# A change to a kernel

A Trainium2 kernel in raw Bass. Each change is traced through the code before it is run; then its result is given, and at the end why.

## The inputs

From the reference program:

~~~python
kernel_name = 'mk_decoder_preln_d2_seqx_r8_4beb38'
~~~

The reference program's inputs, by name, type and shape:

~~~text
x: float32 [4, 256, 256]
ctx_512: float32 [4, 1601, 64]
L0_attn_Wk: float32 [256, 256]
L0_attn_Wv: float32 [256, 256]
L0_attn_Wr: float32 [256, 256]
L0_attn_Wo: float32 [256, 256]
L0_attn_time_decay: float32 [16, 16]
L0_attn_time_first: float32 [16, 16]
L0_xattn_Wq: float32 [2048, 256]
L0_xattn_w_kc_q: float32 [16, 128, 192]
L0_xattn_w_kc_kv: float32 [16, 128, 64]
L0_xattn_W_qr: float32 [16, 192, 64]
L0_xattn_W_kr: float32 [16, 64, 64]
L0_xattn_Wo: float32 [256, 2048]
L0_ffn_gate_weight: float32 [8, 256]
L0_ffn_w1: float32 [8, 256, 256]
L0_ffn_w2: float32 [8, 256, 256]
L1_attn_w_qkv: float32 [3072, 256]
L1_attn_w_o: float32 [256, 2048]
L1_attn_qn_g: float32 [128]
L1_attn_qn_b: float32 [128]
L1_attn_kn_g: float32 [128]
L1_attn_kn_b: float32 [128]
L1_xattn_Wq: float32 [256, 256]
L1_xattn_Wkv_expand: float32 [512, 64]
L1_xattn_Wout: float32 [256, 256]
L1_ffn_router_w: float32 [16, 256]
L1_ffn_router_bias: float32 [16]
L1_ffn_Wu: float32 [16, 256, 128]
L1_ffn_Wg: float32 [16, 256, 128]
L1_ffn_Wd: float32 [16, 128, 256]
L1_ffn_Su: float32 [1, 256, 256]
L1_ffn_Sg: float32 [1, 256, 256]
L1_ffn_Sd: float32 [1, 256, 256]
~~~

## The kernel

This version passes the check below. Parts that the changes do not touch are left out, as marked.

~~~python
from contextlib import ExitStack
import numpy as np
import concourse.bass as bass
from concourse import mybir
P = 128
# ... lines 6 to 11 stand in the diff
LN_EPS = 1e-5
B, T, C = 4, 256, 256
NT = B * T // P
KC = C // P
HALF = 512
L = 1601
LT = (L + P - 1) // P
LREST = L - (LT - 1) * P
D = 64
H = 16
PAIRS = H // 2
# ... lines 23 to 28 stand in the diff
class PsumBanks:
    def __init__(self, psum, filled, emptied):
        self.psum, self.filled_sem, self.emptied_sem = psum, filled, emptied
        self.jobs, self.order, self.count = {}, [], {e: 0 for e in emptied}
        self.taken = {e: 0 for e in emptied}
    def claim(self, key, by):
        assert key not in self.jobs, key
        self.count[by] += 1
        self.jobs[key] = (len(self.order), by, self.count[by])
        self.order.append(key)
# ... lines 39 to 45 left out
    def filled(self, key):
        return self.filled_sem, self.jobs[key][0] + 1
    def emptied(self, key):
        _, by, n = self.jobs[key]
        return self.emptied_sem[by], n
    def take(self, key, by):
        self.taken[by] += 1
        assert self.jobs[key][1:] == (by, self.taken[by]), (key, self.jobs[key], self.taken)
        return self.bank(key)
def decoder(nc, x, ctx_512, L0_attn_Wk, L0_attn_Wv, L0_attn_Wr, L0_attn_Wo, L0_attn_time_decay, L0_attn_time_first,
# ... lines 56 to 60 left out
    with ExitStack() as ctx:
# ... lines 62 to 64 left out
        def sem(name):
            return ctx.enter_context(nc.semaphore(name))
        X = sb("X", [P, NT, C])
# ... lines 68 to 75 left out
        def at(name, offset, shape, dt=F32):
            size = int(np.prod(shape[1:])) * 4
            assert offset + size <= room, (name, offset + size, room)
            return nc.alloc_sbuf_tensor_at(name, shape, dt, offset=arena + offset)
        HN_AT, HT_AT = at("HN", 168192, [P, NT, C]), at("HT", 176384, [P, KC, NT * P])
        HN_3, HT_3 = at("HN_3", 126976, [P, NT, C]), at("HT_3", 135168, [P, KC, NT * P])
        HN, HT = [HN_AT] * 6, [HT_AT] * 6
        HN[2], HT[2] = HN_3, HT_3
# ... lines 84 to 132 left out
        CTX = at("CTX", 151744, [P, PAIRS, B * T])
        g_nat = at("g_nat", 34816, [E0, C])
        g_T = at("g_T", 35840, [P, KC, E0])
        f_w1 = at("f_w1", 0, [P, E0, KC, C])
        f_w2 = at("f_w2", 16384, [P, E0, KC, C])
# ... lines 138 to 140 left out
        f_e = at("f_e", 39424, [P, NT, E1])
        f_b = at("f_b", 40448, [P, NT, E1])
        f_v = at("f_v", 41472, [P, NT, E1])
        f_oh = at("f_oh", 42496, [P, NT, E1])
        f_oh2 = at("f_oh2", 43520, [P, NT, E1])
# ... lines 146 to 164 stand in the diff
        a_mu = at("a_mu", 194816, [P, KC, 20])
        a_ss = at("a_ss", 194976, [P, 4, 4])
        a_gc = at("a_gc", 195072, [P, 2, 2, P])
        a_gs = at("a_gs", 197120, [P, 2, 2, P])
# ... lines 169 to 176 left out
        s_maskb = at("s_maskb", 165632, [P, P], BF16)
        s_identb = at("s_identb", 166144, [P, P], BF16)
        s_mx = at("s_mx", 166656, [P, 3, 4])
        s_nb = at("s_nb", 166720, [P, 3, 4])
# ... lines 181 to 201 stand in the diff
        m_rw = at("m_rw", 163840, [E1, C])
        m_rT = at("m_rT", 164864, [P, KC, E1])
        m_rb = at("m_rb", 164992, [P, E1])
        m_su = at("m_su", 104416, [P, 2, HALF])
# ... lines 206 to 208 left out
        m_wh = at("m_wh", 112672, [P, 3, 3, C], F32R)
        m_wl = at("m_wl", 121888, [P, 3, 3, C], F32R)
        m_HTh = at("m_HTh", 131104, [P, KC, B * T], F32R)
        m_HTl = at("m_HTl", 139296, [P, KC, B * T], F32R)
        filled = sem("bank_filled")
        emptied = {"act": sem("bank_emptied_by_act"), "dve": sem("bank_emptied_by_dve")}
        banks = PsumBanks(PS, filled, emptied)
# ... lines 216 to 225 left out
        moe0_loaded = sem("moe0_weights_loaded")
        gqa_loaded = sem("gqa_weights_loaded")
        gqa_bcast = sem("gqa_tables_loaded")
        masks_loaded = sem("masks_loaded")
        lat_loaded = sem("latent_weights_loaded")
        km_ready = sem("masked_keys_ready")
        v_cleared = sem("padded_values_cleared")
        wo_padded = sem("latent_output_weights_padded")
# ... lines 234 to 242 stand in the diff
        w_low = sem("expert_weights_low_parts")
        h_high = sem("hidden_high_parts")
        h_low = sem("hidden_low_parts")
        stored = sem("output_stored")
# ... lines 247 to 252 left out
        dve_step = sem("dve_step")
# ... lines 254 to 282 left out
        e_shift = sem("logits_shifted")
        e_exp = sem("logits_exponentiated")
# ... lines 285 to 306 left out
        def keys_due(g):
            u, c = divmod(g, CHUNKS)
            b, q = divmod(u - 2, PAIRS)
            return (b + 1, q) if c == 0 and 0 <= q < 4 and 0 <= b < B - 1 else None
# ... lines 311 to 315 left out
        def plain_bank(n):
            return 2 + 2 * (n % 2)
        def key_block(g, j):
            u, c = divmod(g, CHUNKS)
# ... lines 320 to 325 stand in the diff
        def expert(w, e):
            return w[:, e, :] if len(w.shape) == 3 else w[:, e, :, :].rearrange("p k i -> p (k i)")
        A_UNITS = [(b, g, st) for b in range(B) for g in range(HKV) for st in range(2)]
        Y_UNITS = [(b, ct, hg, st) for ct in range(KC) for b in range(B) for hg in range(2) for st in range(2)]
        ctx.enter_context(nc.allow_non_contiguous_dma(reason="small strided loads"))
        block = ctx.enter_context(nc.Block())
        def ended(eng, n):
            eng.drain().then_inc(phase_ended, 1)
            eng.wait_ge(phase_ended, 4 * (n + 1))
        @block.tensor
        def _(pe):
            def begin(key, by):
                ps = banks.claim(key, by)
                if banks.earlier(key) is not None:
                    pe.wait_ge(*banks.emptied(banks.earlier(key)))
                return ps
            def mm(o, a, b, start=True, stop=True, **kw):
                return nc.tensor.matmul(o, a, b, start=start, stop=stop, **kw)
            def turn(key, by, parts):
                ps = begin(key, by)
                c = 0
                for a in parts:
                    r, w = a.shape
                    last = nc.tensor.transpose(ps[0:w, c:c + r], a, ident[0:r, 0:r])
                    c += r
                last.then_inc(filled, 1)
# ... lines 352 to 366 left out
            def split_product(o, parts):
                for i, (ah, al, bh, bl) in enumerate(parts):
                    mm(o, ah, bh, i == 0, False)
                    mm(o, ah, bl, False, False)
                    last = mm(o, al, bh, False, i == len(parts) - 1)
                return last
# ... lines 373 to 429 left out
            def z_jobs(n):
                p, half = n // 2, n % 2
                pe.wait_ge(w1_split, p + 1)
                for j in range(3):
                    ps = begin(("z", p, half, j), "dve")
                    wh, wl = (w[:, :, j * P:(j + 1) * P] for w in z_w[p])
# ... lines 436 to 487 left out
            def turned_scores(g):
# ... lines 489 to 493 left out
                for j in blocks_of(g):
# ... lines 495 to 501 left out
                    mm(ps, KL[b % 2][0:68, lt * P:lt * P + w], QM[u % 2][0:68, :], False, True).then_inc(st_full, 1)
# ... lines 503 to 550 left out
            pe.wait_ge(moe0_loaded, 16 * 5)
            turn(("gT", 0), "act", [g_nat[:, 0:P]])
            turn(("gT", 1), "act", [g_nat[:, P:C]])
            pe.wait_ge(*banks.emptied(("gT", 1)))
            def logits0():
                ps = begin("logits0", "dve")
                for t in range(NT):
                    for kc in range(KC):
                        last = mm(ps[:, t * E0:(t + 1) * E0], HT[2][:, kc, t * P:(t + 1) * P], g_T[:, kc, :], kc == 0, kc == KC - 1)
                last.then_inc(filled, 1)
            def rank0():
                pe.wait_ge(mask_ready, NT - 1)
# ... lines 563 to 607 stand in the diff
                t, g = n // 6, n % 6
                ps = begin(("qkv", t, g), "dve" if g < 5 else "act")
                for kc in range(KC):
                    last = mm(ps, HT[3][:, kc, t * P:(t + 1) * P], a_wT[:, kc, g * HALF:(g + 1) * HALF], kc == 0, kc == 1)
                last.then_inc(filled, 1)
            def qk_turn(n):
                pe.wait_ge(qk_ready, n + 1)
                turn(("qkT", n), "act", [a_m1[:, n % 6, i * P:(i + 1) * P] for i in range(4)])
# ... lines 616 to 662 left out
            def latents():
                pe.wait_ge(lat_loaded, 16 * (4 + B))
# ... lines 665 to 668 left out
                for ct in range(KC):
                    for g in range(2):
                        pe.wait_ge(*banks.emptied(("ylat", g)))
                        ps = begin(("yk", ct, g), "act")
                        mm(ps, y_kvT[:, ct * P:(ct + 1) * P], y_latT[:, 2 * g:2 * g + 2, :]).then_inc(filled, 1)
# ... lines 674 to 732 left out
            def up1(key, by, i, n):
                e, cols = n // 2, slice(n % 2 * HALF, (n % 2 + 1) * HALF)
# ... lines 735 to 761 left out
        def _(act):
            steps = [0]
            def link(ins):
                steps[0] += 1
                ins.then_inc(act_step, 1)
                act.wait_ge(act_step, steps[0])
            def copy_out(key, dst, src=None):
                ps = banks.take(key, "act")
                act.wait_ge(*banks.filled(key))
                nc.scalar.activation(dst, src(ps) if src else ps, ACT.Copy).then_inc(emptied["act"], 1)
            def deviations(k, g):
                act.wait_ge(var_ready, 2 * k + g + 1)
                nc.scalar.activation(rstd[:, 4 * g:4 * g + 4], rstd[:, 4 * g:4 * g + 4], ACT.Sqrt).then_inc(std_ready, 1)
# ... lines 775 to 787 left out
            nc.scalar.activation(r_dec[:, :], r_dec[:, :], ACT.Exp, scale=-1.0).then_inc(decay_exp, 1)
            link(nc.scalar.activation(r_tf[:, :], r_tf[:, :], ACT.Exp))
            ht_out(0)
            for ct in range(KC):
                for half in range(2):
                    cols = slice(half * HALF, (half + 1) * HALF)
                    act.wait_ge(*banks.emptied(("kvr", 0, ct, half)))
                    nc.scalar.activation(r_w[:, ct, cols], r_w[:, ct, cols], ACT.Exp).then_inc(w_exp, 1)
            for ct in range(KC):
                for half in range(2):
                    cols = slice(half * HALF, (half + 1) * HALF)
                    ps = banks.take(("kvr", 2, ct, half), "act")
                    act.wait_ge(*banks.filled(("kvr", 2, ct, half)))
                    nc.scalar.activation(r_sig[:, ct, cols], ps, ACT.Sigmoid).then_inc(emptied["act"], 1)
# ... lines 802 to 806 left out
            for g in range(2):
                for kc in range(KC):
                    act.wait_ge(*banks.filled(("ht", 1, g, kc)))
                    nc.scalar.activation(z_HTh[:, g, kc, :], banks.bank(("ht", 1, g, kc)), ACT.Copy).then_inc(x_high1, 1)
# ... lines 811 to 814 left out
            nc.scalar.activation(*wqr_half(1), ACT.Copy).then_inc(wqr_shift, 1)
# ... lines 816 to 820 left out
            for n in range(2 * PAIRS):
                p, half = n // 2, n % 2
                act.wait_ge(*banks.filled(("q", p, half)))
                for s in range(2):
                    rows = slice(s * D, (s + 1) * D)
                    src = banks.bank(("q", p, half))[rows, :].rearrange("p (b t) -> p b t", b=2)
                    nc.scalar.activation(QALL[rows, p, 2 * half:2 * half + 2, s, :], src, ACT.Copy).then_inc(q_high, 1)
            ended(act, 2)
            def keys(b, q):
                act.wait_ge(kt_full, 4 * b + q + 1)
                w = min(HALF, L - q * HALF)
                nc.scalar.activation(KH[b % 2][:, q * HALF:q * HALF + w], key_bank(b, q)[:, 0:w], ACT.Copy).then_inc(kh_ready, 1)
            def weights(g):
# ... lines 834 to 841 left out
                for j in blocks_of(g):
                    k = key_block(g, j)
                    act.wait_ge(st_full, k + 1)
                    nc.scalar.activation(PW[c][0:rows, j * HALF:(j + 1) * HALF],
                                         PS[0:rows, k % 2 * 512:(k % 2 + 1) * 512], ACT.Exp).then_inc(p_ready, 1)
            def context_out(u):
                b, p = divmod(u, PAIRS)
                act.wait_ge(ctx_part, CHUNKS * (u + 1))
                nc.scalar.activation(CTX[:, p, b * T:(b + 1) * T], CTX_BANK[u % 2][:, 0:T], ACT.Copy).then_inc(ctx_read, 1)
# ... lines 851 to 861 left out
                        keys(*keys_due(g))
            ended(act, 3)
            turned_norm(2)
# ... lines 865 to 907 stand in the diff
                t, g = n // 5, n % 5
                copy_out(("qkT", n), QKT[:, 4 * g:4 * g + 4, t * P:(t + 1) * P])
            def scaled(n):
                act.wait_ge(hinv_ready, n + 1)
                act.wait_ge(m_sum, n + 1)
                for h in range(4):
                    m1 = a_m1[:, n % 6, h * P:(h + 1) * P]
                    ins = nc.scalar.activation(m1, m1, ACT.Copy, scale=a_ss[:, n % 4, h:h + 1])
# ... lines 916 to 978 left out
            for half in range(2):
                for kc in range(KC):
                    cols = slice(half * HALF, (half + 1) * HALF)
                    nc.scalar.activation(m_HTh[:, kc, cols], HT[5][:, kc, cols], ACT.Copy).then_inc(x_high, 1)
            def weights_high(e):
                if e >= 3:
                    act.wait_ge(*banks.filled(("d1", 2 * e - 5, 1)))
                for i, w in enumerate((m_wu, m_wg, m_wd)):
                    nc.scalar.activation(m_wh[:, e % 3, i, :], expert(w, e), ACT.Copy).then_inc(w_high, 1)
            def hidden_high(n):
# ... lines 989 to 991 left out
                nc.scalar.activation(m_hh[:, n % 3, :], m_h[:, n % 3, :], ACT.Copy).then_inc(h_high, 1)
            act.wait_ge(moe1_loaded, 16 * 11)
            weights_high(0)
            for n in range(2 * E1X + 1):
# ... lines 996 to 1004 left out
                if n == 0:
                    act.wait_ge(e_shift, 2)
                    nc.scalar.activation(f_e[:, :, :], f_e[:, :, :], ACT.Exp).then_inc(e_exp, 1)
# ... lines 1008 to 1011 left out
        def _(dve):
            steps = [0]
            def link(ins):
                steps[0] += 1
                ins.then_inc(dve_step, 1)
                dve.wait_ge(dve_step, steps[0])
            V = nc.vector
            def copy_out(key, dst, src=None):
                ps = banks.take(key, "dve")
                dve.wait_ge(*banks.filled(key))
                V.tensor_copy(dst, src(ps) if src else ps).then_inc(emptied["dve"], 1)
            def normalise(k, g, before=None):
                tiles = range(4 * g, 4 * g + 4)
                for t in tiles:
                    if before is not None:
                        before(t)
                    V.bn_stats(stats[:, t, :], X[:, t, :]).then_inc(dve_step, 1)
                steps[0] += 4
                for t in tiles:
                    dve.wait_ge(dve_step, steps[0] - 3 + t - 4 * g)
                    V.bn_aggr(mv[:, t, :], stats[:, t, :]).then_inc(dve_step, 1)
                steps[0] += 4
                dve.wait_ge(dve_step, steps[0])
                r = rstd[:, 4 * g:4 * g + 4]
                V.tensor_scalar(r, mv[:, 4 * g:4 * g + 4, 1], LN_EPS, None, ALU.add).then_inc(var_ready, 1)
                dve.wait_ge(std_ready, 2 * k + g + 1)
                link(V.reciprocal(r, r))
                for t in tiles:
                    V.tensor_scalar(HN[k][:, t, :], X[:, t, :], mv[:, t, 0:1], rstd[:, t:t + 1],
                                    ALU.subtract, ALU.mult).then_inc(hn_ready, 1)
# ... lines 1042 to 1044 left out
            def added(tag):
                def add(t):
# ... lines 1047 to 1053 left out
            def residual(key, t):
                ps = banks.take(key, "dve")
                dve.wait_ge(*banks.filled(key))
                V.tensor_tensor(X[:, t, :], X[:, t, :], ps[:, 0:C], ALU.add).then_inc(emptied["dve"], 1)
# ... lines 1058 to 1066 left out
            for ct in range(KC):
                for half in range(2):
                    cols = slice(half * HALF, (half + 1) * HALF)
                    ps = banks.take(("kvr", 0, ct, half), "dve")
                    dve.wait_ge(*banks.filled(("kvr", 0, ct, half)))
                    V.tensor_scalar(r_w[:, ct, cols], ps, -10.0, 10.0, ALU.max, ALU.min).then_inc(emptied["dve"], 1)
# ... lines 1073 to 1077 left out
                    V.tensor_tensor(r_wv[:, ct, cols], r_w[:, ct, cols], ps, ALU.mult).then_inc(emptied["dve"], 1)
# ... lines 1079 to 1082 left out
            for ct in range(KC):
# ... lines 1084 to 1087 left out
                V.tensor_tensor(r_num[:, ct, :], r_num[:, ct, :], r_sig[:, ct, :], ALU.mult).then_inc(rw_ready, 1)
            for g in range(2):
                normalise(1, g, added("ro"))
            for g in range(2):
                for kc in range(KC):
# ... lines 1093 to 1095 left out
                    V.tensor_tensor(z_HTl[:, g, kc, :], ps, z_HTh[:, g, kc, :].bitcast(F32), ALU.subtract).then_inc(emptied["dve"], 1)
# ... lines 1097 to 1112 left out
            def rotate(n):
                p, half, s = n // 2, n % 2, n % 2
                for j in range(3):
# ... lines 1116 to 1121 left out
                    V.tensor_tensor(zs[:, s, j, :], ps, sinq[:, j, :], ALU.mult).then_inc(emptied["dve"], 1)
# ... lines 1123 to 1140 left out
            def keys(b, q):
                dve.wait_ge(kh_ready, 4 * b + q + 1)
                w = min(HALF, L - q * HALF)
                cols = slice(q * HALF, q * HALF + w)
                V.tensor_tensor(KL[b % 2][0:D, cols], key_bank(b, q)[0:D, 0:w], KH[b % 2][0:D, cols].bitcast(F32),
                                ALU.subtract).then_inc(kl_ready, 1)
# ... lines 1147 to 1163 left out
            def maximum_rows(u):
# ... lines 1165 to 1167 left out
                V.tensor_tensor(QM[u % 2][64:68, :].rearrange("p (j t) -> p j t", j=4),
                                maxima_turned(u).unsqueeze(1).to_broadcast([4, 4, P]),
                                ident[0:4, 0:4].unsqueeze(2).to_broadcast([4, 4, P]), ALU.mult).then_inc(qm_ready, 1)
            def normalised(u):
# ... lines 1172 to 1176 left out
                V.tensor_tensor(out_, out_, CTX_BANK[u % 2][:, 0:T], ALU.mult).then_inc(norm_done, 1)
# ... lines 1178 to 1195 left out
            def bcast(a, n):
                return a.unsqueeze(2).to_broadcast([P, a.shape[1], n])
            def first_choice(src, E, dst, m):
                link(V.tensor_reduce(f_mx[:, m, :], src, AX, ALU.max))
                link(V.tensor_tensor(f_v[:, :, 0:E], src, bcast(f_mx[:, m, :], E), ALU.is_equal))
# ... lines 1201 to 1221 stand in the diff
            V.tensor_tensor(f_b[:, :, 0:E0], lg, bcast(f_mx[:, 0, :], E0), ALU.subtract).then_inc(e_shift, 1)
            link(V.memset(f_pre[:, 0, :], 0.0))
            for t in range(1, NT):
                dve.wait_ge(mask_ready, t - 1) if t > 1 else None
                V.tensor_tensor(f_pre[:, t, 0:E0], f_pre[:, t - 1, 0:E0], f_oh[:, t - 1, 0:E0], ALU.add).then_inc(mask_ready, 1)
            dve.wait_ge(e_exp, 1)
# ... lines 1228 to 1238 stand in the diff
                if n >= 2:
                    dve.wait_ge(*banks.emptied((key[0], n - 2, key[2])))
                for tt in range(2):
                    t = 4 * (n % 2) + 2 * key[2] + tt
                    ins = V.scalar_tensor_tensor(X[:, t, :], ps[:, tt * C:(tt + 1) * C], f_comb[:, t, e:e + 1], X[:, t, :],
                                                 ALU.mult, ALU.add)
                ins.then_inc(emptied["dve"], 1)
            def centre(kc):
                for g in range(5):
                    dve.wait_ge(*banks.emptied(("awT", kc, g)))
                for h in (0, 10):
                    qk = a_wT[:, kc, h * P:(h + 10) * P].rearrange("p (h d) -> p h d", d=P)
                    mu = a_mu[:, kc, h:h + 10]
                    link(V.tensor_reduce(mu, qk, AX, ALU.add))
# ... lines 1253 to 1273 stand in the diff
                return a.unsqueeze(1).to_broadcast([P, 4, a.shape[1]])
            def m1_of(n):
                return a_m1[:, n % 6, :].rearrange("p (h d) -> p h d", h=4)
            def parts(n):
                i, s = n % 5 // 4, n // 5 % 2
                key = ("qkv", n // 5, n % 5)
                ps = banks.take(key, "dve")
# ... lines 1281 to 1289 left out
                V.tensor_tensor(m2[:, :, 64:128], src[:, :, 0:64], table(a_gs[:, i, s, 64:128]), ALU.mult).then_inc(m_part, 1)
                V.tensor_reduce(a_ss[:, n % 4, :], a_sq[:, n % 2, :].rearrange("p (h d) -> p h d", h=4), AX,
                                ALU.add).then_inc(emptied["dve"], 1)
                dve.wait_ge(*banks.emptied(key))
                V.tensor_scalar(a_ss[:, n % 4, :], a_ss[:, n % 4, :], 1.0 / P, LN_EPS, ALU.mult, ALU.add).then_inc(hvar_ready, 1)
# ... lines 1295 to 1305 left out
            def softmax_units(tag, units, base_n, scale, after):
                for k in range(len(units) + 4):
                    if k < len(units):
# ... lines 1309 to 1316 left out
                        V.tensor_scalar(s_nb[:, k % 3, :], s_mx[:, k % 3, :], -scale, None, ALU.mult).then_inc(sh_ready, 1)
# ... lines 1318 to 1340 left out
            for half in range(2):
                for kc in range(KC):
                    cols = slice(half * HALF, (half + 1) * HALF)
                    dve.wait_ge(x_high, KC * half + kc + 1)
                    V.tensor_tensor(m_HTl[:, kc, cols], HT[5][:, kc, cols], m_HTh[:, kc, cols].bitcast(F32),
                                    ALU.subtract).then_inc(x_low, 1)
            dve.wait_ge(moe1_loaded, 16 * 11)
            def hidden(n):
# ... lines 1349 to 1354 left out
                V.tensor_tensor(m_h[:, n % 3, :], m_su[:, n % 2, :], ps, ALU.mult).then_inc(emptied["dve"], 1)
# ... lines 1356 to 1358 left out
            V.tensor_tensor(f_e[:, :, :], f_l[:, :, :], bcast(f_mx[:, 0, :], E1), ALU.subtract).then_inc(e_shift, 1)
# ... lines 1360 to 1365 left out
            dve.wait_ge(e_exp, 2)
# ... lines 1367 to 1379 left out
        def _(pool):
            G = nc.gpsimd
            steps = [0]
            def link(ins):
                steps[0] += 1
                ins.then_inc(pool_step, 1)
                pool.wait_ge(pool_step, steps[0])
            link(G.memset(r_ones[:, :], 1.0))
            G.memset(ones[:, :], 1.0).then_inc(ones_set, 1)
            G.memset(KVR[:, :, LT - 1, :], 0.0).then_inc(kv_cleared, 1)
            pool.wait_ge(kv_loaded, 16 * (2 * B + 2))
# ... lines 1391 to 1396 left out
            pool.drain().then_inc(kv_roped, 1)
            ended(pool, 0)
            G.memset(W2[:, :, :, :], 0.0).then_inc(w2_cleared, 1)
            def split(p):
                w = W1[:, :, 3 * P * p:3 * P * (p + 1)]
                link(G.tensor_copy(z_w[p][0][:, :, :], w))
                G.tensor_tensor(z_w[p][1][:, :, :], w, z_w[p][0][:, :, :].bitcast(F32), ALU.subtract).then_inc(w1_split, 1)
# ... lines 1404 to 1406 left out
            def doubled(b):
                for s in range(2):
                    G.tensor_copy(DUP[:, :, s * D:(s + 1) * D], KVR[:, b, :, :]).then_inc(dup_ready, 1)
# ... lines 1410 to 1419 left out
            pool.drain().then_inc(rows_set, 1)
            def added_up(u):
                for i in range(5):
# ... lines 1423 to 1427 left out
                    G.tensor_tensor(ACC[:, :], PW[0][:, :] if i == 0 else ACC[:, :], PW[i + 1][:, :], ALU.add).then_inc(acc_step, 1)
# ... lines 1429 to 1431 left out
                G.tensor_tensor(WS[u % 2][:, :], ACC[:, 0:HALF], ACC[:, HALF:2 * HALF], ALU.add).then_inc(acc_step, 1)
                pool.wait_ge(acc_step, ADDS * u + 6)
                pool.wait_ge(p_ready, LT * (u + 1))
                G.tensor_tensor(WS[u % 2][0:LREST, :], WS[u % 2][0:LREST, :], PW[6][0:LREST, :], ALU.add).then_inc(acc_step, 1)
# ... lines 1436 to 1443 left out
            def head_tables(i, s):
                pool.wait_ge(gqa_bcast, 16 * 6)
                gain, bias = a_gb[:, 2 * i, :], a_gb[:, 2 * i + 1, :]
                link(G.tensor_tensor(a_gc[:, i, s, :], a_cos[:, s, :], gain, ALU.mult))
                link(G.tensor_tensor(a_gs[:, i, s, 0:64], a_sin[:, s, 0:64], gain[:, 64:128], ALU.mult))
                link(G.tensor_tensor(a_gs[:, i, s, 64:128], a_sin[:, s, 64:128], gain[:, 0:64], ALU.mult))
                link(G.tensor_tensor(a_bt[:, i, s, :], a_cos[:, s, :], bias, ALU.mult))
                link(G.tensor_tensor(a_tmp[:, s, 0:64], a_sin[:, s, 0:64], bias[:, 64:128], ALU.mult))
# ... lines 1452 to 1463 stand in the diff
                G.tensor_tensor(a_m1[:, n % 6, :], a_m1[:, n % 6, :], a_m2[:, n % 2, :], ALU.add).then_inc(m_sum, 1)
            def biased(n):
                i, s = n % 5 // 4, n // 5 % 2
                m1 = a_m1[:, n % 6, :].rearrange("p (h d) -> p h d", h=4)
                pool.wait_ge(m_scaled, n + 1)
                G.tensor_tensor(m1, m1, a_bt[:, i, s, :].unsqueeze(1).to_broadcast([P, 4, P]), ALU.add).then_inc(qk_ready, 1)
# ... lines 1470 to 1475 left out
            G.memset(y_v[:, :, :, :, :], 0.0).then_inc(v_cleared, 1)
# ... lines 1477 to 1500 left out
            for ot in range(KC):
                G.tensor_copy(y_wop[:, ot, :, 0:16], y_wo[:, ot, :].rearrange("p (h d) -> p h d", h=H)).then_inc(wo_padded, 1)
            ended(pool, 8)
            pool.wait_ge(moe1_loaded, 16 * 11)
            def weights_low(e):
                for i, w in enumerate((m_wu, m_wg, m_wd)):
                    pool.wait_ge(w_high, 3 * e + i + 1)
                    G.tensor_tensor(m_wl[:, e % 3, i, :], expert(w, e), m_wh[:, e % 3, i, :].bitcast(F32),
                                    ALU.subtract).then_inc(w_low, 1)
            weights_low(0)
            for n in range(2 * E1X):
# ... lines 1512 to 1514 left out
                G.tensor_tensor(m_hl[:, n % 3, :], m_h[:, n % 3, :], m_hh[:, n % 3, :].bitcast(F32), ALU.subtract).then_inc(h_low, 1)
            ended(pool, 9)
        @block.sync
        def _(sp):
# ... lines 1519 to 1521 left out
            for t in range(NT):
                sp.dma_start(X[:, t, :], xv[t]).then_inc(x_loaded[t // 4], 16)
# ... lines 1524 to 1554 left out
            for u in range(UNITS):
# ... lines 1556 to 1558 left out
                for h in range(2):
                    sp.dma_start(QM[u % 2][0:D, h * T:(h + 1) * T].bitcast(F32),
                                 QALL[h * D:(h + 1) * D, p, b, h, :].bitcast(F32)).then_inc(qh_moved[u % 2], 16)
            sp.wait_ge(phase_ended, 4 * 4)
            sp.dma_start(g_nat[:, :], L0_ffn_gate_weight).then_inc(moe0_loaded, 16)
            sp.dma_start(f_rev[:, :, :], rev_c).then_inc(moe0_loaded, 16)
            sp.dma_start(f_tri[:, :], tri_c).then_inc(moe0_loaded, 16)
            sp.dma_start(f_w1[:, :, :, :], L0_ffn_w1.rearrange("e (k p) i -> p e k i", p=P)).then_inc(moe0_loaded, 16)
            sp.dma_start(f_w2[:, :, :, :], L0_ffn_w2.rearrange("e (k p) i -> p e k i", p=P)).then_inc(moe0_loaded, 16)
            sp.dma_start(a_nat[:, :, :], L1_attn_w_qkv.rearrange("(o p) c -> p o c", p=P)).then_inc(gqa_loaded, 16)
            sp.dma_start(a_wo[:, :, :], L1_attn_w_o.rearrange("(o p) k -> p o k", p=P)).then_inc(gqa_loaded, 16)
            sp.wait_ge(phase_ended, 4 * 5)
            sp.dma_start(a_cos[:, :, :], cos1_c).then_inc(gqa_bcast, 16)
# ... lines 1572 to 1577 stand in the diff
            sp.dma_start(y_wq[:, :, :], L1_xattn_Wq.rearrange("(o p) i -> p o i", p=P)).then_inc(lat_loaded, 16)
            sp.dma_start(y_wo[:, :, :], L1_xattn_Wout.rearrange("(o p) i -> p o i", p=P)).then_inc(lat_loaded, 16)
            sp.dma_start(y_wkv[:, :, :], L1_xattn_Wkv_expand.rearrange("(o p) i -> p o i", p=P)).then_inc(lat_loaded, 16)
            for b in range(B):
                sp.dma_start(y_lat[:, 2 * b:2 * b + 2, :], ctx_512[b, 0:T, :].rearrange("(t p) d -> p t d", p=P)).then_inc(lat_loaded, 16)
            sp.dma_start(y_hm[:, :], hmask_c).then_inc(lat_loaded, 16)
            sp.wait_ge(km_ready, 2 * KC * B)
# ... lines 1585 to 1588 left out
            for it in range(2):
                sp.dma_start(m_wg[:, E1 + it, :, :], L1_ffn_Sg[0, :, it * P:(it + 1) * P].rearrange("(k p) i -> p k i", p=P)).then_inc(moe1_loaded, 16)
# ... lines 1591 to 1593 left out
            for it in range(2):
                sp.dma_start(m_wu[:, E1 + it, :, :], L1_ffn_Su[0, :, it * P:(it + 1) * P].rearrange("(k p) i -> p k i", p=P)).then_inc(moe1_loaded, 16)
            sp.dma_start(f_rev[:, :, :], rev_c).then_inc(moe1_loaded, 16)
            sp.wait_ge(phase_ended, 4 * 10)
            for t in range(NT):
                sp.dma_start(ov[t], X[:, t, :]).then_inc(stored, 16)
# ... lines 1600 to 1608 left out
    half = QW // 2
# ... lines 1610 to 1635 left out
def kernel(**inputs):
# ... lines 1637 to 1643 left out
    for name in _INS + _CONSTS:
        a = _np.ascontiguousarray(inputs[name] if name in inputs else consts[name])
        arrays[f"in_{name}_dram"] = a
        args.append(nc.dram_tensor(f"in_{name}_dram", a.shape, _mybir.dt.from_np(a.dtype), kind="ExternalInput").ap())
    for i, (shape, dtype) in enumerate(_OUTS):
        dt = _mybir.dt.from_np(_np.dtype(dtype))
        args.append(nc.dram_tensor(f"out_{i}_dram", shape, dt, kind="ExternalOutput").ap())
# ... lines 1651 to 1654 left out
~~~

## The check

Each version is built for the chip and then run in the instruction-level simulator with its race detector on. The run must end, and the outputs must be finite and agree with the reference within bounds. A version can fail by a data race, a semaphore race, a deadlock, NaN or inf, wrong values, a read of memory that it has not written, or a refusal by the build. The simulator fills memory that was never written with NaN and refuses most reads of bytes that still belong to an earlier tile.

## Change 1, to the kernel above

~~~diff
--- before.py
+++ after.py
@@ -6,6 +6,8 @@
 F32 = mybir.dt.float32
 F32R = mybir.dt.float32r
 BF16 = mybir.dt.bfloat16
+U32 = mybir.dt.uint32
+IndirectOffsetOnAxis = bass.IndirectOffsetOnAxis
 ALU = mybir.AluOpType
 ACT = mybir.ActivationFunctionType
 AX = mybir.AxisListType.X
@@ -23,6 +25,7 @@
 QW = 192
 E0, E1 = 8, 16
 CAP0 = 160
+SLOTS0 = E0 * CAP0
 E1X = E1 + 2
 HKV = 4
 NEG = -1e30
@@ -146,19 +149,22 @@
         f_pre = at("f_pre", 44544, [P, NT, E1])
         f_mx = at("f_mx", 45568, [P, 4, NT])
         f_comb = at("f_comb", 45824, [P, NT, E1X])
-        f_h = at("f_h", 47104, [P, 3, KC, HALF])
-        f_w1l, f_w2l = (at(f"f_w{i + 1}l", 16384 * i, [P, E0, KC, C], F32R) for i in range(2))
-        f_hl = at("f_hl", 47104, [P, 3, KC, HALF], F32R)
-        f_hh = at("f_hh", 126976, [P, 3, KC, HALF], F32R)
-        f_HTh = at("f_HTh", 143360, [P, KC, B * T], F32R)
-        f_HTl = at("f_HTl", 151552, [P, KC, B * T], F32R)
-        f_wh = at("f_wh", 159744, [P, 3, 2, KC * C], F32R)
+        xs0 = nc.dram_tensor("slot_rows_3", [SLOTS0, C], F32, kind="Internal").ap()
+        ys0 = nc.dram_tensor("slot_results_3", [SLOTS0, C], F32, kind="Internal").ap()
+        f_base = at("f_base", 46848, [P, E0])
+        f_slot = at("f_slot", 46880, [P, NT])
+        f_idx = at("f_idx", 46912, [P, NT], U32)
+        f_xT = at("f_xT", 47104, [P, KC, SLOTS0])
+        f_hT = at("f_hT", 57344, [P, 2, KC * CAP0])
+        f_yg = at("f_yg", 159744, [P, NT, C])
+        f_xg = at("f_xg", 168192, [P, SLOTS0 // P, C])
+        f_y = at("f_y", 178432, [CAP0 // 2, 3, 2 * C])
         a_nat = at("a_nat", 61440, [P, 24, C])
         a_wo = at("a_wo", 86016, [P, KC, H * P])
         QKT = at("QKT", 0, [P, 20, B * T])
         a_wT = at("a_wT", 102400, [P, KC, 24 * P])
-        a_woT = at("a_woT", 126976, [P, H, C])
-        a_v = at("a_v", 143360, [P, NT, HKV * P])
+        a_woT = at("a_woT", 143360, [P, H, C])
+        a_v = at("a_v", 126976, [P, NT, HKV * P])
         a_sq = at("a_sq", 86016, [P, 2, HALF])
         a_m1 = at("a_m1", 90112, [P, 6, HALF])
         a_m2 = at("a_m2", 190720, [P, 2, HALF])
@@ -181,21 +187,21 @@
         s_sm = at("s_sm", 166784, [P, 3, 4])
         s_ri = at("s_ri", 166848, [P, 4, 4])
         y_lat = at("y_lat", 159744, [P, B * 2, D])
-        y_wq = at("y_wq", 143360, [P, KC, C])
-        y_wo = at("y_wo", 145408, [P, KC, C])
-        y_wkv = at("y_wkv", 147456, [P, 4, D])
-        y_wqT = at("y_wqT", 148480, [P, KC, C])
-        y_kvT = at("y_kvT", 152576, [D, 4 * P])
-        y_latT = at("y_latT", 154624, [D, B, T])
-        y_hm = at("y_hm", 158720, [P, 8])
+        y_wq = at("y_wq", 126976, [P, KC, C])
+        y_wo = at("y_wo", 129024, [P, KC, C])
+        y_wkv = at("y_wkv", 131072, [P, 4, D])
+        y_wqT = at("y_wqT", 132096, [P, KC, C])
+        y_kvT = at("y_kvT", 136192, [D, 4 * P])
+        y_latT = at("y_latT", 138240, [D, B, T])
+        y_hm = at("y_hm", 142336, [P, 8])
         y_kr = at("y_kr", 86016, [P, KC, B * T])
         y_km = at("y_km", 0, [P, B, KC, 8, T], F32)
-        y_q = at("y_q", 126976, [P, KC, B * T])
+        y_q = at("y_q", 143360, [P, KC, B * T])
         PAD = 32
         y_v = at("y_v", 184576, [P, B, 2, H, PAD])
-        y_ax = [at("y_ax0", 176384, [P, 2, B * T]), at("y_ax1", 135168, [P, 2, B * T])]
+        y_ax = [at("y_ax0", 176384, [P, 2, B * T]), at("y_ax1", 151552, [P, 2, B * T])]
         y_wop = at("y_wop", 168192, [P, KC, H, PAD])
-        y_woT = at("y_woT", 143360, [P, 4, C])
+        y_woT = at("y_woT", 126976, [P, 4, C])
         m_wu = at("m_wu", 0, [P, E1X, KC, P])
         m_wg = at("m_wg", 65536, [P, E1X, KC, P])
         m_wd = at("m_wd", 83968, [P, E1X, C])
@@ -234,9 +240,14 @@
         moe1_loaded = sem("moe1_weights_loaded")
         x_high1 = sem("normalised_high_parts_2")
         w1_split = sem("folded_query_weights_split")
-        x_high0, x_low0 = sem("normalised_high_parts_3"), sem("normalised_low_parts_3")
-        w_high0, w_low0 = sem("expert_weights_high_parts_3"), sem("expert_weights_low_parts_3")
-        h_high0, h_low0 = sem("hidden_high_parts_3"), sem("hidden_low_parts_3")
+        slots_cleared = sem("slot_rows_cleared")
+        slots_zeroed = sem("slot_rows_zeroed")
+        slots_ready = sem("token_slots_ready")
+        rows_sent = sem("token_rows_sent")
+        res_added = sem("token_results_added")
+        rows_back = [sem(f"slot_rows_loaded_{g}") for g in range(SLOTS0 // P // 2)]
+        res_sent = [sem(f"slot_results_sent_{i}") for i in range(3)]
+        res_back = [sem(f"token_results_loaded_{t}") for t in range(NT)]
         x_high = sem("normalised_high_parts")
         x_low = sem("normalised_low_parts")
         w_high = sem("expert_weights_high_parts")
@@ -320,6 +331,8 @@
             return LT * u + 2 * c + j
         def blocks_of(g):
             return range(2 if g % CHUNKS < 6 else 1)
+        GROUP0 = [((e + 1) * CAP0 - 1) // (2 * P) for e in range(E0)]
+        NEXT0 = [range(GROUP0[e] + 1 if e else 0, GROUP0[min(e + 1, E0 - 1)] + 1) for e in range(E0)]
         def wqr_half(s):
             swapped, plain = (w[:, :].rearrange("r (h s i) -> r h s i", h=H, s=2) for w in (WqrS, WqrT))
             return swapped[:, :, s, :], plain[:, :, 1 - s, :]
@@ -563,45 +576,46 @@
                 ps = begin("rank0", "dve")
                 mm(ps[:, 0:NT * E0], f_tri[:, :], f_oh[:, :, 0:E0], True, False)
                 mm(ps[:, 0:NT * E0], ones[:, :], f_pre[:, :, 0:E0], False, True).then_inc(filled, 1)
-            def up0(n, it):
-                e, cols = n // 2, slice(n % 2 * HALF, (n % 2 + 1) * HALF)
-                pe.wait_ge(w_low0, 2 * (e + 1))
-                if n < 2:
-                    pe.wait_ge(x_low0, 2 * (n + 1))
-                ps = begin(("u0", n, it), "act")
-                parts = []
-                for kc in range(KC):
-                    o = kc * C + it * P
-                    parts.append((f_wh[:, e % 3, 0, o:o + P], f_w1l[:, e, kc, it * P:(it + 1) * P],
-                                  f_HTh[:, kc, cols], f_HTl[:, kc, cols]))
-                split_product(ps, parts).then_inc(filled, 1)
-            def down0(n):
-                e, s = n // 2, n % 3
-                pe.wait_ge(h_low0, n + 1)
+            def slots_turned(g):
+                pe.wait_ge(rows_back[g], 16)
+                turn(("xg", g), "dve" if g % 2 else "act",
+                     [f_xg[:, j, kc * P:(kc + 1) * P] for kc in range(KC) for j in (2 * g, 2 * g + 1)])
+            def up0(e):
+                pe.wait_ge(*banks.emptied(("xg", GROUP0[e])))
+                if e >= 1:
+                    pe.wait_ge(*banks.emptied(("xg", GROUP0[e] - 1))) if GROUP0[e] else None
+                ps = begin(("u0", e), "act")
+                for it in range(KC):
+                    for kc in range(KC):
+                        last = mm(ps[:, it * CAP0:(it + 1) * CAP0], f_w1[:, e, kc, it * P:(it + 1) * P],
+                                  f_xT[:, kc, e * CAP0:(e + 1) * CAP0], kc == 0, kc == KC - 1)
+                last.then_inc(filled, 1)
+            def down0(e):
+                pe.wait_ge(*banks.emptied(("u0", e)))
+                ps = begin(("d0", e), "dve")
                 for i in range(2):
-                    ps = begin(("d0", n, i), "dve")
-                    for tt in range(2):
-                        o = (2 * i + tt) * P
-                        last = split_product(ps[:, tt * C:(tt + 1) * C], [
-                            (f_hh[:, s, it, o:o + P], f_hl[:, s, it, o:o + P],
-                             f_wh[:, e % 3, 1, it * C:(it + 1) * C], f_w2l[:, e, it, :]) for it in range(KC)])
-                    last.then_inc(filled, 1)
+                    for it in range(KC):
+                        o = it * CAP0 + i * CAP0 // 2
+                        last = mm(ps[0:CAP0 // 2, i * C:(i + 1) * C], f_hT[:, e % 2, o:o + CAP0 // 2], f_w2[:, e, it, :],
+                                  it == 0, it == KC - 1)
+                last.then_inc(filled, 1)
+            def qkv_weights(kc):
+                pe.wait_ge(gqa_loaded, 32)
+                for g in range(6):
+                    turn(("awT", kc, g), "act", [a_nat[:, 4 * g + i, kc * P:(kc + 1) * P] for i in range(4)])
             logits0()
-            for n in range(2 * E0 + 2):
-                if n < 2 * E0:
-                    for it in range(KC):
-                        up0(n, it)
-                if n == 1:
-                    rank0()
-                if n >= 2:
-                    down0(n - 2)
-                if n in (2, 4):
-                    kc = n // 2 - 1
-                    pe.wait_ge(gqa_loaded, 32)
-                    for g in range(6):
-                        turn(("awT", kc, g), "act", [a_nat[:, 4 * g + i, kc * P:(kc + 1) * P] for i in range(4)])
+            qkv_weights(0)
+            rank0()
+            qkv_weights(1)
             for g in range(8):
                 turn(("awo", g), "act", [a_wo[:, ot, h * P:(h + 1) * P] for h in (2 * g, 2 * g + 1) for ot in range(KC)])
+            for e in range(E0 + 1):
+                if e < E0:
+                    for g in NEXT0[e]:
+                        slots_turned(g)
+                    up0(e)
+                if e >= 1:
+                    down0(e - 1)
             turn_x(3)
             ended(pe, 5)
             def qkv(n):
@@ -865,43 +879,25 @@
             ended(act, 4)
             copy_out(("gT", 0), g_T[:, 0, :], lambda ps: ps[:, 0:E0])
             copy_out(("gT", 1), g_T[:, 1, :], lambda ps: ps[:, 0:E0])
-            for half in range(2):
-                for kc in range(KC):
-                    cols = slice(half * HALF, (half + 1) * HALF)
-                    nc.scalar.activation(f_HTh[:, kc, cols], HT[2][:, kc, cols], ACT.Copy).then_inc(x_high0, 1)
-            def weights_high(e):
-                if e >= 3:
-                    act.wait_ge(*banks.filled(("d0", 2 * e - 5, 1)))
-                for i, w in enumerate((f_w1, f_w2)):
-                    nc.scalar.activation(f_wh[:, e % 3, i, :], expert(w, e), ACT.Copy).then_inc(w_high0, 1)
-            def gelus(n):
-                for it in range(KC):
-                    key = ("u0", n, it)
-                    ps = banks.take(key, "act")
-                    act.wait_ge(*banks.filled(key))
-                    if n >= 3 and it == 0:
-                        act.wait_ge(*banks.filled(("d0", n - 3, 1)))
-                    nc.scalar.activation(f_h[:, n % 3, it, :], ps, ACT.Gelu).then_inc(emptied["act"], 1)
-                act.wait_ge(*banks.emptied(("u0", n, KC - 1)))
-                nc.scalar.activation(f_hh[:, n % 3, :, :], f_h[:, n % 3, :, :], ACT.Copy).then_inc(h_high0, 1)
-            act.wait_ge(moe0_loaded, 16 * 5)
-            weights_high(0)
-            weights_high(1)
-            for n in range(2 * E0):
-                gelus(n)
-                if n % 2 == 0 and 2 <= n // 2 + 1 < E0:
-                    weights_high(n // 2 + 1)
-                if n == 0:
-                    act.wait_ge(e_shift, 1)
-                    nc.scalar.activation(f_e[:, :, 0:E0], f_b[:, :, 0:E0], ACT.Exp).then_inc(e_exp, 1)
-                if n in (2, 4):
-                    kc = n // 2 - 1
-                    for g in range(6):
-                        copy_out(("awT", kc, g), a_wT[:, kc, g * HALF:(g + 1) * HALF])
+            for g in range(6):
+                copy_out(("awT", 0, g), a_wT[:, 0, g * HALF:(g + 1) * HALF])
+            act.wait_ge(e_shift, 1)
+            nc.scalar.activation(f_e[:, :, 0:E0], f_b[:, :, 0:E0], ACT.Exp).then_inc(e_exp, 1)
+            for g in range(6):
+                copy_out(("awT", 1, g), a_wT[:, 1, g * HALF:(g + 1) * HALF])
             for g in range(8):
-                if g % 4 == 0:
-                    deviations(3, g // 4)
                 copy_out(("awo", g), a_woT[:, 2 * g:2 * g + 2, :])
+            for e in range(E0):
+                for g in NEXT0[e]:
+                    if g % 2 == 0:
+                        copy_out(("xg", g), f_xT[:, :, 2 * g * P:2 * (g + 1) * P], lambda ps: ps.rearrange("p (k s) -> p k s", k=KC))
+                ps = banks.take(("u0", e), "act")
+                act.wait_ge(*banks.filled(("u0", e)))
+                if e >= 2:
+                    act.wait_ge(*banks.filled(("d0", e - 2)))
+                nc.scalar.activation(f_hT[:, e % 2, :], ps[:, 0:KC * CAP0], ACT.Gelu).then_inc(emptied["act"], 1)
+            for g in range(2):
+                deviations(3, g)
             ht_out(3)
             ended(act, 5)
             def qk_out(n):
@@ -1201,21 +1197,8 @@
                 link(V.tensor_tensor(f_v[:, :, 0:E], f_v[:, :, 0:E], f_rev[:, :, 0:E], ALU.mult))
                 link(V.tensor_reduce(f_mx[:, 3, :], f_v[:, :, 0:E], AX, ALU.max))
                 link(V.tensor_tensor(dst, f_v[:, :, 0:E], bcast(f_mx[:, 3, :], E), ALU.is_equal))
-            for half in range(2):
-                for kc in range(KC):
-                    cols = slice(half * HALF, (half + 1) * HALF)
-                    dve.wait_ge(x_high0, KC * half + kc + 1)
-                    V.tensor_tensor(f_HTl[:, kc, cols], HT[2][:, kc, cols], f_HTh[:, kc, cols].bitcast(F32),
-                                    ALU.subtract).then_inc(x_low0, 1)
-            def weights_low(e):
-                for i, (w, wl) in enumerate(((f_w1, f_w1l), (f_w2, f_w2l))):
-                    dve.wait_ge(w_high0, 2 * e + i + 1)
-                    V.tensor_tensor(expert(wl, e), expert(w, e), f_wh[:, e % 3, i, :].bitcast(F32),
-                                    ALU.subtract).then_inc(w_low0, 1)
             lg = f_l[:, :, 0:E0]
             dve.wait_ge(moe0_loaded, 16 * 5)
-            weights_low(0)
-            weights_low(1)
             copy_out("logits0", lg, lambda ps: ps[:, 0:NT * E0].rearrange("p (t e) -> p t e", t=NT))
             dve.wait_ge(*banks.emptied("logits0"))
             first_choice(lg, E0, f_oh[:, :, 0:E0], 0)
@@ -1228,11 +1211,16 @@
             link(V.tensor_reduce(f_mx[:, 1, :], f_e[:, :, 0:E0], AX, ALU.add))
             link(V.reciprocal(f_mx[:, 2, :], f_mx[:, 1, :]))
             ps = banks.take("rank0", "dve")
+            rank = ps[:, 0:NT * E0].rearrange("p (t e) -> p t e", t=NT)
             dve.wait_ge(*banks.filled("rank0"))
-            V.scalar_tensor_tensor(f_comb[:, :, 0:E0], ps[:, 0:NT * E0].rearrange("p (t e) -> p t e", t=NT), float(CAP0),
-                                   f_oh[:, :, 0:E0], ALU.is_lt, ALU.mult).then_inc(emptied["dve"], 1)
+            link(V.tensor_scalar(f_v[:, :, 0:E0], rank, float(CAP0), float(1 << 16), ALU.is_ge, ALU.mult))
+            dve.wait_ge(slots_cleared, 1)
+            V.tensor_tensor(f_v[:, :, 0:E0], f_v[:, :, 0:E0], rank, ALU.add).then_inc(emptied["dve"], 1)
             dve.wait_ge(*banks.emptied("rank0"))
-            link(V.tensor_tensor(f_comb[:, :, 0:E0], f_comb[:, :, 0:E0], bcast(f_mx[:, 2, :], E0), ALU.mult))
+            link(V.tensor_tensor(f_v[:, :, 0:E0], f_v[:, :, 0:E0], f_base[:, :].unsqueeze(1).to_broadcast([P, NT, E0]), ALU.add))
+            link(V.tensor_tensor(f_v[:, :, 0:E0], f_v[:, :, 0:E0], f_oh[:, :, 0:E0], ALU.mult))
+            link(V.tensor_reduce(f_slot[:, :], f_v[:, :, 0:E0], AX, ALU.add))
+            V.tensor_copy(f_idx[:, :], f_slot[:, :]).then_inc(slots_ready, 1)
             def weigh(key, n, e):
                 ps = banks.take(key, "dve")
                 dve.wait_ge(*banks.filled(key))
@@ -1253,21 +1241,26 @@
                     link(V.tensor_scalar(mu, mu, 1.0 / P, None, ALU.mult))
                     link(V.tensor_tensor(qk, qk, mu.unsqueeze(2).to_broadcast([P, 10, P]), ALU.subtract))
                     yield
-            for n in range(2 * E0 - 1):
-                if n % 2 == 0 and n // 2 + 2 < E0:
-                    weights_low(n // 2 + 2)
-                for i in range(2):
-                    weigh(("d0", n, i), n, n // 2)
-                if n == 4:
-                    centring = [centre(0), centre(1)]
-                if n in (4, 6, 8, 10):
-                    next(centring[(n - 4) // 4])
-            dve.wait_ge(*banks.emptied(("d0", 2 * E0 - 2, 1)))
-            normalise(3, 0)
-            for i in range(2):
-                weigh(("d0", 2 * E0 - 1, i), 2 * E0 - 1, E0 - 1)
-            dve.wait_ge(*banks.emptied(("d0", 2 * E0 - 1, 1)))
-            normalise(3, 1)
+            def result(t):
+                dve.wait_ge(res_back[t], 16)
+                V.scalar_tensor_tensor(X[:, t, :], f_yg[:, t, :], f_mx[:, 2, t:t + 1], X[:, t, :],
+                                       ALU.mult, ALU.add).then_inc(res_added, 1)
+                dve.wait_ge(res_added, t + 1)
+            for kc in range(KC):
+                for _ in centre(kc):
+                    pass
+            for e in range(E0 + 1):
+                for g in NEXT0[e] if e < E0 else ():
+                    if g % 2:
+                        copy_out(("xg", g), f_xT[:, :, 2 * g * P:2 * (g + 1) * P], lambda ps: ps.rearrange("p (k s) -> p k s", k=KC))
+                if e >= 1:
+                    ps = banks.take(("d0", e - 1), "dve")
+                    dve.wait_ge(*banks.filled(("d0", e - 1)))
+                    if e >= 4:
+                        dve.wait_ge(res_sent[(e - 1) % 3], 16 * ((e - 1) // 3))
+                    V.tensor_copy(f_y[:, (e - 1) % 3, :], ps[0:CAP0 // 2, :]).then_inc(emptied["dve"], 1)
+            normalise(3, 0, result)
+            normalise(3, 1, result)
             ht_out(3)
             ended(dve, 5)
             def table(a):
@@ -1452,12 +1445,23 @@
                 link(G.tensor_tensor(a_tmp[:, s, 64:128], a_sin[:, s, 64:128], bias[:, 0:64], ALU.mult))
                 link(G.tensor_tensor(a_bt[:, i, s, :], a_bt[:, i, s, :], a_tmp[:, s, :], ALU.add))
                 pool.drain().then_inc(tables_ready, 1)
-            for n in range(2 * E0):
-                if n < 4:
-                    head_tables(n // 2, n % 2)
-                pool.wait_ge(h_high0, n + 1)
-                G.tensor_tensor(f_hl[:, n % 3, :, :], f_h[:, n % 3, :, :], f_hh[:, n % 3, :, :].bitcast(F32),
-                                ALU.subtract).then_inc(h_low0, 1)
+            G.memset(f_yg[:, :, :], 0.0)
+            for e in range(E0):
+                G.memset(f_base[:, e:e + 1], float(e * CAP0))
+            G.memset(f_xg[:, :, :], 0.0)
+            pool.drain().then_inc(slots_cleared, 1)
+            pool.wait_ge(slots_zeroed, 16)
+            pool.wait_ge(slots_ready, 1)
+            for t in range(NT):
+                G.indirect_dma_start(xs0, IndirectOffsetOnAxis(ap=f_idx[:, t:t + 1], axis=0), HN[2][:, t, :], None,
+                                     bounds_check=SLOTS0 - 1, oob_is_err=False).then_inc(rows_sent, 16)
+            for n in range(4):
+                head_tables(n // 2, n % 2)
+            for i in range(3):
+                pool.wait_ge(res_sent[i], 16 * len(range(i, E0, 3)))
+            for t in range(NT):
+                G.indirect_dma_start(f_yg[:, t, :], None, ys0, IndirectOffsetOnAxis(ap=f_idx[:, t:t + 1], axis=0),
+                                     bounds_check=SLOTS0 - 1, oob_is_err=False).then_inc(res_back[t], 16)
             ended(pool, 5)
             def rotated(n):
                 pool.wait_ge(m_part, n + 1)
@@ -1572,6 +1576,16 @@
             sp.dma_start(a_sin[:, :, :], sin1_c).then_inc(gqa_bcast, 16)
             for i, a in enumerate((L1_attn_qn_g, L1_attn_qn_b, L1_attn_kn_g, L1_attn_kn_b)):
                 sp.dma_start(a_gb[:, i, :], a.partition_broadcast(P)).then_inc(gqa_bcast, 16)
+            sp.wait_ge(slots_cleared, 1)
+            sp.dma_start(xs0.rearrange("(j p) c -> p j c", p=P), f_xg[:, :, :]).then_inc(slots_zeroed, 16)
+            sp.wait_ge(rows_sent, 16 * NT)
+            for g in range(SLOTS0 // P // 2):
+                sp.dma_start(f_xg[:, 2 * g:2 * g + 2, :],
+                             xs0[2 * g * P:2 * (g + 1) * P, :].rearrange("(j p) c -> p j c", p=P)).then_inc(rows_back[g], 16)
+            for e in range(E0):
+                sp.wait_ge(*banks.emptied(("d0", e)))
+                sp.dma_start(ys0[e * CAP0:(e + 1) * CAP0, :].rearrange("(i p) c -> p i c", i=2),
+                             f_y[:, e % 3, :].rearrange("p (i c) -> p i c", i=2)).then_inc(res_sent[e % 3], 16)
             sp.wait_ge(phase_ended, 4 * 6)
             sp.dma_start(s_mask[:, :], mask_c).then_inc(masks_loaded, 16)
             sp.wait_ge(*banks.filled(("a", "o", len(A_UNITS) - 1)))
~~~

### Trace

1. The diff, in order.
 - New names U32 and IndirectOffsetOnAxis, and SLOTS0 = 1280.
 - The split expert buffers go. In come DRAM `xs0`, `ys0` and SBUF `f_base`, `f_slot`, `f_idx`, `f_xT`, `f_hT`, `f_yg`, `f_xg`, `f_y`. `a_woT` and `a_v` swap places, and the `y_*` buffers move with them.
 - Semaphores: six removed, 21 added. GROUP0 and NEXT0 added.
 - PE: `slots_turned`, per-expert `up0`/`down0`, and awT/awo turns moved ahead.
 - ACT: copies and Gelu per expert; both `deviations(3, ·)` at the end.
 - DVE: slot arithmetic, `result(t)`, `f_y` copies.
 - Pool: memsets, eight scatters, head tables, eight gathers.
 - SP: zeroing, five reloads, eight stores.

2. Small buffers. `f_comb` ends at 45824 + 8*18*4 = 46400. `f_base` is 46848..46880, `f_slot` ..46912, `f_idx` ..46944. `f_xT` is 47104 + 2*1280*4 = 57344, `f_hT` + 2560 = 59904, below `a_nat` at 61440. No overlap.

3. Large buffers. `f_yg` is 159744..167936, `f_xg` 168192..178432, `f_y` 178432..184576. The last two share bytes with HN_AT (168192) and HT_AT (176384), which normalise(3) and ht_out(3) write in this same phase. Does a write come too early? `normalise(3, 0, result)` first waits `res_back[t]`. The gathers behind it follow `pool.wait_ge(res_sent[i], ...)`, so every store out of `f_y` has landed. Those stores follow every d0, which follows every transpose of `f_xg`. ACT reaches HT[3] only through hn_ready and PE. Ordered.

4. The swap. `a_woT` now spans 143360..159744, so awo copies no longer land on HN[2]/HT[2] (126976..143360), which scatters still read. `a_v` takes 126976..143360, written in the next phase. The `y_wq`..`y_hm` and `y_woT` group moves by −16384 with `a_v`; `y_q` and `y_ax1` move by +16384 with `a_woT`. `y_hm` starts at 142336, where `y_latT` ends; `y_ax1` ends at 159744, where `y_lat` starts. Each load keeps the same relation to the buffer under it: `y_wq` loads after the last "o" bank is filled, when `a_v` has been read.

5. GROUP0 = ((e+1)*160−1)//256 gives 0,1,1,2,3,3,4,4. NEXT0 gives {0,1},{},{2},{3},{},{4},{},{}: groups 0..4 once each, matching five `rows_back`. up0(0) needs slots 0..159: group 0. up0(3) needs 480..639: waits 2 and 1. up0(7) needs 1120..1279: waits 4, and 3. Enough each time.

6. Bank order. DVE claims: logits0, rank0, xg1, d0(0), d0(1), xg3, d0(2)... At e=3 PE issues xg3, u0(3), d0(2); DVE takes xg3 then d0(2). ACT takes awT0, awT1, awo, xg0, u0(0), u0(1), xg2, u0(2), as claimed. The `take` assertion holds.

7. Can the front deadlock? rank0 needs seven mask_ready, which DVE supplies after logits0. ACT's e_shift wait sits after the awT0 copies, and DVE reaches e_shift without awT. DVE's new `dve.wait_ge(slots_cleared, 1)` needs only Pool memsets. Pool then waits for slots_zeroed (SP, after slots_cleared) and slots_ready (DVE). `centre` waits for awT copies, which ACT makes without waiting for anything later. No cycle.

8. Slot arithmetic. `f_v` = 65536*(rank >= 160) + rank + 160e, masked by the one-hot and summed. Each step is linked; the addition has one PSUM input, as the Trainium skill's PSUM page requires. Values stay below 2^24, so the uint32 conversion is exact. Kept tokens get distinct slots if rank is the count of earlier tokens, as the former `is_lt` on CAP0 implies; the table `f_tri` is left out. Dropped tokens exceed 1279 and the bounds check skips them.

9. DRAM rows. Pool clears `f_xg`, drains, SP zeroes all 1280 rows of `xs0`, and only then do the scatters start. SP waits rows_sent 128 = 8*16, the total, so no partial count is trusted. Slot j*128+p reloads into `f_xg[p, j]`. Do the eight scatters race? They are unordered in completion, since the Trainium skill's DMA page does not order the writes of two DMAs with no wait between them, but their actual rows are disjoint. A checker treating every indirect write as the whole `xs0` could object; nothing printed shows that.

10. Experts. The turn fills columns kc*256 + (slot in group), and the copy splits k=2. up0 writes 2*160 = 320 columns in one bank, its two accumulation groups run one after the other, so the second start flag clears only bits, not finished data. `i * CAP0 // 2` is 0 or 80; down0 writes [80, 256] twice. `f_hT` slot reuse at e >= 2 waits for d0(e−2). Plain fp32 products replace split ones without losing accuracy.

11. `f_y` reuse: DVE at e=4 (expert 3) waits res_sent[0] >= 16; at e=7 (expert 6) >= 32. Each slot's semaphore has only one store in flight. Pool waits 48, 48, 32 for experts {0,3,6}, {1,4,7}, {2,5}: counts agree. Stored row e*160 + i*80 + p matches the slot number.

12. Results. `f_yg` is zeroed before the gathers, with a drain and later waits between, so skipped rows read zero, not NaN. `result` multiplies by `f_mx[:, 2, t]`, the linked reciprocal, adds X, and waits res_added t+1 before bn_stats. Dropped tokens leave X as before. The removed f_comb product covers the same factor.

13. Removed waits. ACT no longer waits moe0_loaded, but reads no such weights; PE keeps its wait of 80 before up0. Both awT and awo turns follow gqa_loaded 32. `deviations(3, 0)` at ACT's end is reached without normalise(3), so DVE's std_ready wait is met.

14. Left-out lines: Pool's end of phase 4 before its memset of `f_yg`, which lies in CTX, is not printed; `ended(pool, 5)` afterwards implies it earlier in the sequence.

15. No fault is found. The riskiest new access is the group of scatters into `xs0`, closed by distinct slots and `sp.wait_ge(rows_sent, 16 * NT)`; next is HT[3] over `f_y`, closed by the res_sent and res_back chain. The forecast is a pass, with some doubt over how indirect writes are judged for races.

Verdict before the run: it passes the check (chance of passing: 76 in 100).

### Result

The version passed the check. It also gave the right result on a Trainium2 chip.

## Why change 1 passed

A near version failed with a data race:

~~~text
RaceCondition: Single-core race (core 0)
READ(X) without proper synchronization with prior op WRITE(X) which is DVE instruction #721, but this READ is only synchronized with DVE instructions through #720.
[cut]
~~~

From that version to this one:

~~~diff
--- before.py
+++ after.py
@@ -245,4 +245,5 @@
         slots_ready = sem("token_slots_ready")
         rows_sent = sem("token_rows_sent")
+        res_added = sem("token_results_added")
         rows_back = [sem(f"slot_rows_loaded_{g}") for g in range(SLOTS0 // P // 2)]
         res_sent = [sem(f"slot_results_sent_{i}") for i in range(3)]
@@ -1243,5 +1244,7 @@
             def result(t):
                 dve.wait_ge(res_back[t], 16)
-                link(V.scalar_tensor_tensor(X[:, t, :], f_yg[:, t, :], f_mx[:, 2, t:t + 1], X[:, t, :], ALU.mult, ALU.add))
+                V.scalar_tensor_tensor(X[:, t, :], f_yg[:, t, :], f_mx[:, 2, t:t + 1], X[:, t, :],
+                                       ALU.mult, ALU.add).then_inc(res_added, 1)
+                dve.wait_ge(res_added, t + 1)
             for kc in range(KC):
                 for _ in centre(kc):
~~~

The easiest place to break is the helper that `normalise` calls before each `bn_stats`. The Vector engine page says its per-op DRAIN does not make a same-engine read-after-write safe, so `bn_stats` needs an explicit drain or a wait that only the finished update of `X[:, t, :]` can satisfy.

In the near version `result` used `link`, which adds 1 to `steps[0]` and waits for that value on `dve_step`. Each `bn_stats` in the loop also increments `dve_step`, but `steps[0] += 4` follows only after the loop. From a starting count s, the first `link` waits s+1, which only its own update supplies. The first `bn_stats` then makes s+2. The second `link` waits s+2, already supplied by that `bn_stats`, while its own update brings s+3. By the fourth tile the wait is s+4 and the update brings s+7.

The message fits: the read of X is ordered only through #720, likely the first tile's `bn_stats`, and not after #721, likely the second tile's update. It names no reader; the `bn_stats` of that tile is likely.

Here `then_inc(res_added, 1)` and `dve.wait_ge(res_added, t + 1)` use a semaphore that only these eight updates increment, so t+1 means update t has finished. `dve_step` is left to `bn_stats`, matching `steps[0] - 3 + t - 4 * g`. The rule comes from the code's counts, that page and the message.

The trace in hindsight. Step 12 decided it: it quotes the wait on `res_added` before `bn_stats`. It does not say why `link` would fail there, and step 15 ranks the scatters as riskiest instead.

Step 4 is false in "HN[2]/HT[2] (126976..143360), which scatters still read": they read only `HN[2]`, 126976..135168.

Step 8 is false in "Each step is linked": four of the six slot operations are; the addition of `rank` signals `emptied["dve"]` and the last copy signals `slots_ready`.

Step 14 rests on left-out lines. The pass settles step 9's doubt, that the checker might object to the scatters, and the chip gave the right result.

To carry over. When a helper that waits on a running count is called inside a loop whose own instructions increment the same semaphore before the count is updated, recount the second trip: the wait may be met by the loop's instruction instead of the helper's.
